# Key projection of the last channel block moved into the value matmul, and prompt logits for later batches folded into the score matmul

A Trainium2 kernel in Tile, reviewed for correctness before it was run.

## The reference

~~~python
import numpy as np
import jax
import jax.numpy as jnp
def _softmax(x, axis=-1):
    return jax.nn.softmax(x, axis=axis)
def _gelu(x):
    return jax.nn.gelu(x, approximate=True)
def _silu(x):
    return jax.nn.silu(x)
def _sigmoid(x):
    return jax.nn.sigmoid(x)
def _layernorm(x, axis=-1, eps=1e-05):
    m = jnp.mean(x, axis=axis, keepdims=True)
    v = jnp.var(x, axis=axis, keepdims=True)
    return (x - m) / jnp.sqrt(v + eps)
def _scatter_add(tgt, idx, src, axis=0):
    return tgt.at[idx].add(src)
def _segment_sum(src, seg, n):
    return jax.ops.segment_sum(src, seg, n)
kernel_name = 'mk_xattn_seq_d1_seqx_r4_088bf2'
def setup_inputs(seed: int=0):
    np.random.seed(seed)
    _w = jnp.asarray
    def _rec_inputs():
        import jax
        import jax.numpy as jnp
        _rk = jax.random.key(seed)
        x = -0.000719 + 1.001 * jax.random.normal(jax.random.fold_in(_rk, 1), (8, 112, 320), jnp.float32)
        _lenS = 112 - jax.random.randint(jax.random.fold_in(_rk, 7), (8,), 0, max(1, 112 // 4) + 1, jnp.int32)
        _lenS2 = 375 - jax.random.randint(jax.random.fold_in(_rk, 8), (8,), 0, max(1, 375 // 4) + 1, jnp.int32)
        _ctx_2048P = jax.random.normal(jax.random.fold_in(_rk, 11), (8, 16, 512), jnp.float32)
        _ctx_2048c = jax.random.dirichlet(jax.random.fold_in(_rk, 511), 0.3 * jnp.ones((16,), jnp.float32), (8, 375))
        _ctx_2048t = jnp.einsum('bsk,bkd->bsd', _ctx_2048c, _ctx_2048P)
        _ctx_2048t = _ctx_2048t * jax.lax.rsqrt(jnp.mean(jnp.square(_ctx_2048t)) + 1e-12) * 0.953939
        ctx_2048 = 0.00257118 + 0.99863 * (_ctx_2048t + 0.3 * jax.random.normal(jax.random.fold_in(_rk, 611), (8, 375, 512), jnp.float32))
        fside_S_0 = jax.random.uniform(jax.random.fold_in(_rk, 12), (112,), jnp.float32, 0.0, 0.999706)
        return (x, ctx_2048, fside_S_0)
    x, ctx_2048, fside_S_0 = _rec_inputs()
    def _L0_xattn_setup():
        import jax, jax.numpy as jnp
        import numpy as np
        HEADS = 20
        NUM_TOKENS = 4
        IP_SCALE = 1.0
        SEM_SCALE = 0.5
        RESCALE = 1.0
        EPS = 1e-12
        def _l2norm(x, axis=-1):
            n = jnp.sqrt(jnp.sum(x * x, axis=axis, keepdims=True))
            return x / jnp.maximum(n, EPS)
        key = jax.random.key(seed)
        ks = jax.random.split(key, 10)
        B, S, C = (2, 256, 320)
        T, E = (81, 512)
        inp = {'hidden_states': jax.random.normal(ks[0], (B, S, C), jnp.float32), 'encoder_hidden_states': jax.random.normal(ks[1], (B, T, E), jnp.float32), 'spatial_mask': jax.random.uniform(ks[2], (S,), jnp.float32), 'W_q': jax.random.normal(ks[3], (C, C), jnp.float32) * C ** (-0.5), 'W_k': jax.random.normal(ks[4], (E, C), jnp.float32) * E ** (-0.5), 'W_v': jax.random.normal(ks[5], (E, C), jnp.float32) * E ** (-0.5), 'W_k_ip': jax.random.normal(ks[6], (E, C), jnp.float32) * E ** (-0.5), 'W_v_ip': jax.random.normal(ks[7], (E, C), jnp.float32) * E ** (-0.5), 'W_out': jax.random.normal(ks[8], (C, C), jnp.float32) * C ** (-0.5), 'b_out': jnp.zeros((C,), jnp.float32)}
        return inp
    _L0_xattn_all = _L0_xattn_setup()
    _L0_xattn_in = {k: v for k, v in _L0_xattn_all.items() if k in ('W_q', 'W_k', 'W_v', 'W_k_ip', 'W_v_ip', 'W_out', 'b_out')}
    del _L0_xattn_all
    return {'x': x, 'ctx_2048': ctx_2048, 'fside_S_0': fside_S_0, 'L0_xattn_W_q': _L0_xattn_in['W_q'], 'L0_xattn_W_k': _L0_xattn_in['W_k'], 'L0_xattn_W_v': _L0_xattn_in['W_v'], 'L0_xattn_W_k_ip': _L0_xattn_in['W_k_ip'], 'L0_xattn_W_v_ip': _L0_xattn_in['W_v_ip'], 'L0_xattn_W_out': _L0_xattn_in['W_out'], 'L0_xattn_b_out': _L0_xattn_in['b_out']}
def reference(x, ctx_2048, fside_S_0, L0_xattn_W_q, L0_xattn_W_k, L0_xattn_W_v, L0_xattn_W_k_ip, L0_xattn_W_v_ip, L0_xattn_W_out, L0_xattn_b_out):
    import jax
    import jax.numpy as jnp
    def _L0_xattn_ref(hidden_states, encoder_hidden_states, spatial_mask, W_q, W_k, W_v, W_k_ip, W_v_ip, W_out, b_out):
        import jax, jax.numpy as jnp
        import numpy as np
        HEADS = 20
        NUM_TOKENS = 4
        IP_SCALE = 1.0
        SEM_SCALE = 0.5
        RESCALE = 1.0
        EPS = 1e-12
        def _l2norm(x, axis=-1):
            n = jnp.sqrt(jnp.sum(x * x, axis=axis, keepdims=True))
            return x / jnp.maximum(n, EPS)
        B, S, C = hidden_states.shape
        H = HEADS
        Dh = C // H
        attn_scale = Dh ** (-0.5)
        residual = hidden_states
        text_ehs = encoder_hidden_states[:, :-NUM_TOKENS]
        ip_ehs = encoder_hidden_states[:, -NUM_TOKENS:]
        def heads(x):
            return x.reshape(B, -1, H, Dh).transpose(0, 2, 1, 3)
        q = heads(hidden_states @ W_q)
        k_t = heads(text_ehs @ W_k)
        v_t = heads(text_ehs @ W_v)
        scores_t = jnp.einsum('bhsd,bhtd->bhst', q, k_t) * attn_scale
        probs_t = jax.nn.softmax(scores_t, axis=-1)
        text_out = jnp.einsum('bhst,bhtd->bhsd', probs_t, v_t)
        text_out = text_out.transpose(0, 2, 1, 3).reshape(B, S, C)
        k_ip = heads(ip_ehs @ W_k_ip)
        v_ip = heads(ip_ehs @ W_v_ip)
        attn_scores = jnp.einsum('bhsd,bhnd->bhsn', q, k_ip) * attn_scale
        qsem = jnp.einsum('bhst,bte->bhse', probs_t, text_ehs)
        qsem = _l2norm(qsem)
        ip_n = _l2norm(ip_ehs)
        sem = jnp.einsum('bhse,bne->bhsn', qsem, ip_n)
        sem = jax.lax.stop_gradient(sem)
        fused = attn_scores + SEM_SCALE * sem
        probs_ip = jax.nn.softmax(fused, axis=-1)
        probs_ip = probs_ip * spatial_mask[None, None, :, None]
        ip_out = jnp.einsum('bhsn,bhnd->bhsd', probs_ip, v_ip)
        ip_out = ip_out.transpose(0, 2, 1, 3).reshape(B, S, C)
        out = text_out + IP_SCALE * ip_out
        out = out @ W_out + b_out
        out = out + residual
        return out / RESCALE
    x = _L0_xattn_ref(x, ctx_2048, fside_S_0, L0_xattn_W_q, L0_xattn_W_k, L0_xattn_W_v, L0_xattn_W_k_ip, L0_xattn_W_v_ip, L0_xattn_W_out, L0_xattn_b_out)
    return x
_drawn_inputs = setup_inputs
def setup_inputs(seed=0):
    import zlib
    import numpy as np
    out = dict(_drawn_inputs(seed))
    spreads = {'L0_xattn_b_out': (0.0, 0.1)}
    factors = {}
    for name, (base, spread) in spreads.items():
        noise = np.random.default_rng([zlib.crc32(name.encode()), seed]).standard_normal(out[name].shape)
        drawn = base * np.exp(spread * noise) if base else spread * noise
        out[name] = jnp.asarray(drawn.astype(out[name].dtype))
    for name, factor in factors.items():
        out[name] = (out[name] * factor).astype(out[name].dtype)
    return out
~~~

## The kernel before

This version passed the check below.

~~~python
from contextlib import ExitStack
import concourse.bass as bass
import concourse.tile as tile
from concourse import mybir
from concourse.masks import make_identity
from concourse._compat import with_exitstack
F32 = mybir.dt.float32
AF = mybir.ActivationFunctionType
ALU = mybir.AluOpType
AX = mybir.AxisListType
HEADS = 20
NIP = 4
SEM_SCALE = 0.5
EPS = 1e-12
@with_exitstack
def kernel_body(
    ctx: ExitStack,
    tc: tile.TileContext,
    x: bass.AP,
    ehs: bass.AP,
    smask: bass.AP,
    w_q: bass.AP,
    w_k: bass.AP,
    w_v: bass.AP,
    w_k_ip: bass.AP,
    w_v_ip: bass.AP,
    w_out: bass.AP,
    b_out: bass.AP,
    out: bass.AP,
):
    nc = tc.nc
    P = 128
    B, S, C = x.shape
    T, E = ehs.shape[1:]
    H = HEADS
    D = C // H
    TT = T - NIP
    NT = (T + P - 1) // P
    TP = NT * P
    NE = E // P
    HC = P // D
    NC = (C + P - 1) // P
    CP = NC * P
    RG = 32
    HN = H * NIP
    VW = NIP + 1 + D
    UW = TT + VW
    UV = UW - D
    SCALE = D ** -0.5
    N = B * NIP
    GROUP = 4
    NG = H // GROUP
    BLK = TP // RG
    QN = P // RG
    WC = [UW - c * P for c in range(NT)]
    OFF = [QN * sum(WC[:c]) for c in range(NT)]
    UCOL = QN * sum(WC)
    GCOL = [sum(UV - k * P for k in range(c)) for c in range(NT + 1)]
    assert (H, D, NC, NT, P) == (20, 16, 3, 3, 128) and RG == 2 * D
    groups = [[i * HC + 2 * a + r for a in range(GROUP)] for i in range(2) for r in range(2)]
    groups.append([2 * HC + a for a in range(GROUP)])
    const = ctx.enter_context(tc.tile_pool(name="const", bufs=1))
    io = ctx.enter_context(tc.tile_pool(name="io", bufs=2))
    work = ctx.enter_context(tc.tile_pool(name="work", bufs=2))
    small = ctx.enter_context(tc.tile_pool(name="small", bufs=3))
    dram = ctx.enter_context(tc.tile_pool(name="dram", bufs=2, space=bass.MemoryType.DRAM))
    ps_qd = ctx.enter_context(tc.tile_pool(name="ps_qd", bufs=4, space=bass.MemoryType.PSUM))
    ps_sc = ctx.enter_context(tc.tile_pool(name="ps_sc", bufs=2, space=bass.MemoryType.PSUM))
    ps_mm = ctx.enter_context(tc.tile_pool(name="ps_mm", bufs=2, space=bass.MemoryType.PSUM))
    def bank(name, spare=False):
        if spare:
            return ps_sc.tile([P, 512], F32, tag="sc", name=name)
        return ps_mm.tile([P, 512], F32, tag="mm", name=name)
    engines = {mybir.EngineType.PE, mybir.EngineType.SP, mybir.EngineType.DVE}
    ctx.enter_context(tc.manual_schedule(engines=engines))
    prologue = ctx.enter_context(ExitStack())
    prologue.enter_context(tc.manual_schedule())
    x_sb = const.tile([S, B, C], F32, tag="x_sb", name="x_sb")
    wq_sb = const.tile([P, NC, CP], F32, tag="wq_sb", name="wq_sb")
    wk_sb = const.tile([P, NE, CP], F32, tag="wk_sb", name="wk_sb")
    wv_sb = const.tile([P, NE, C], F32, tag="wv_sb", name="wv_sb")
    wip = work.tile([P, UCOL], F32, tag="u", name="wip")
    wkip_sb = wip[:, : NE * CP].rearrange("p (e f) -> p e f", f=CP)
    wvip_sb = wip[:, NE * CP : NE * (CP + C)].rearrange("p (e f) -> p e f", f=C)
    wo_sb = const.tile([P, NC, C], F32, tag="wo_sb", name="wo_sb")
    ip_sb = const.tile([N, E], F32, tag="ip_sb", name="ip_sb")
    sm_sb = const.tile([S, 1], F32, tag="sm_sb", name="sm_sb")
    bias_sb = const.tile([S, C], F32, tag="bias_sb", name="bias_sb")
    FULL = C // P
    REST = C - FULL * P
    def load_channels(eng, t, w):
        eng.dma_start(t[:, :FULL, :C], w[: FULL * P, :].rearrange("(i p) f -> p i f", p=P))
        eng.dma_start(t[:REST, FULL, :C], w[FULL * P :, :])
    def load_embed(eng, t, w):
        eng.dma_start(t[:, :, :C], w.rearrange("(e p) f -> p e f", p=P))
    def spread(eng, t):
        v = t[:, :, FULL * P :].rearrange("p k (a r d) -> p k a r d", r=2, d=D)
        for a in (3, 2, 1):
            eng.tensor_copy(v[:, :, a, 0, :], v[:, :, a // 2, a % 2, :])
        eng.memset(v[:, :, :, 1, :], 0.0)
    def load_ctx(b):
        ct = io.tile([P, NT, E], F32, tag="ct", name=f"ct_{b}")
        for c in range(NT):
            rows = min(P, T - c * P)
            some = rows - rows % 16
            nc.sync.dma_start(ct[:some, c, :], ehs[b, c * P : c * P + some, :])
            if some < rows:
                nc.sync.dma_start(ct[some:rows, c, :], ehs[b, c * P + some : c * P + rows, :])
        return ct
    loaded = {0: load_ctx(0)}
    nc.scalar.dma_start(ip_sb, ehs[:, TT:, :])
    nc.scalar.dma_start(x_sb[:, 0, :], x[0])
    load_channels(nc.scalar, wq_sb, w_q)
    load_embed(nc.sync, wk_sb, w_k)
    wv_in = work.tile([P, BLK, P], F32, tag="xgT", name="wv_in")
    wv_in = wv_in.rearrange("p j k -> p (j k)")[:, : NE * C].rearrange("p (e f) -> p e f", f=C)
    load_embed(nc.sync, wv_in, w_v)
    ident = const.tile([P, P], F32, tag="ident", name="ident")
    make_identity(nc, ident)
    nc.gpsimd.memset(wq_sb[REST:, FULL, :], 0.0)
    half = const.tile([P, P], F32, tag="half", name="half")
    nc.gpsimd.memset(half, 1.0)
    for q in range(QN):
        nc.gpsimd.memset(half[q * RG : (q + 1) * RG, q * RG : (q + 1) * RG], 0.5)
    hmask = const.tile([P, HC], F32, tag="hmask", name="hmask")
    nc.vector.tensor_reduce(
        hmask, ident.rearrange("p (h d) -> p h d", d=D), AX.X, ALU.add
    )
    nc.vector.tensor_scalar_mul(hmask, hmask, SCALE)
    emask = const.tile([P, 2], F32, tag="emask", name="emask")
    nc.vector.tensor_reduce(
        emask, hmask.rearrange("p (g r) -> p r g", r=2), AX.X, ALU.add
    )
    ug = const.tile([P, GCOL[NT]], F32, tag="ug", name="ug")
    for c in range(NT):
        nc.gpsimd.memset(ug[:, GCOL[c + 1] - 1 : GCOL[c + 1]], 1.0)
    NX = 2
    x_ring = []
    for i in range(NX):
        xt = const.tile([P, QN, TP], F32, tag=f"xg_{i}", name=f"xg_{i}")
        nc.gpsimd.memset(xt, 0.0)
        x_ring.append(xt)
    attn_ring = []
    for i in range(2):
        attn_ring.append(const.tile([S, CP], F32, tag=f"attn_{i}", name=f"attn_{i}"))
    def more_constants():
        nc.gpsimd.memset(wo_sb[REST:, FULL, :], 0.0)
        for at in attn_ring:
            nc.gpsimd.memset(at[:, C:], 0.0)
    ipT = const.tile([P, NE, N], F32, tag="ipT", name="ipT")
    ipnT = const.tile([P, NE, N], F32, tag="ipnT", name="ipnT")
    kipb = const.tile([P, NC, B, HC, NIP], F32, tag="kipb", name="kipb")
    vipd = dram.tile([N, C], F32, tag="vipd", name="vipd", bufs=1)
    def order_values():
        wv_by = wv_sb.rearrange("p e (a g d) -> p e a g d", g=NG, d=D)
        for i in range(FULL):
            nc.vector.tensor_copy(
                wv_by[:, :, :, 2 * i : 2 * i + 2, :],
                wv_in[:, :, i * P : (i + 1) * P].rearrange("p e (a r d) -> p e a r d", r=2, d=D),
            )
        nc.vector.tensor_copy(
            wv_by[:, :, :, 2 * FULL, :],
            wv_in[:, :, FULL * P :].rearrange("p e (a d) -> p e a d", d=D),
        )
    def normalised_prompts():
        sq = work.tile([N, E], F32, tag="ipn", name="ipsq", bufs=1)
        ss = small.tile([N, 1], F32, tag="ipss", name="ipss", bufs=1)
        nc.vector.tensor_tensor_reduce(
            out=sq, in0=ip_sb, in1=ip_sb, scale=1.0, scalar=0.0, op0=ALU.mult, op1=ALU.add,
            accum_out=ss,
        )
        nc.vector.tensor_scalar_max(ss, ss, EPS * EPS)
        rn = small.tile([N, 1], F32, tag="iprn", name="iprn", bufs=1)
        nc.scalar.activation(rn, ss, AF.Sqrt)
        nc.vector.reciprocal(rn, rn)
        ipn = work.tile([N, E], F32, tag="ipn", name="ipn", bufs=1)
        nc.vector.tensor_scalar(ipn, ip_sb, rn, 0.5, op0=ALU.mult, op1=ALU.mult)
        yield
        for src, dst, n in ((ipn, ipnT, "n"), (ip_sb, ipT, "r")):
            ps = bank(f"ps_ipT{n}")
            for e in range(NE):
                nc.tensor.transpose(
                    ps[:, e * N : (e + 1) * N], src[:, e * P : (e + 1) * P], ident[:N, :N]
                )
            nc.vector.tensor_copy(
                dst, ps[:, : NE * N].rearrange("p (e n) -> p e n", n=N)
            )
        yield
    def prompt_projections():
        for i in range(NC):
            ps = bank(f"ps_kip{i}")
            for e in range(NE):
                nc.tensor.matmul(
                    ps[:, :N],
                    wkip_sb[:, e, i * P : (i + 1) * P],
                    ipT[:, e, :],
                    start=(e == 0),
                    stop=(e == NE - 1),
                )
            kip = work.tile([P, N], F32, tag="kip", name=f"kip_{i}")
            nc.scalar.copy(kip, ps[:, :N])
            nc.vector.tensor_tensor(
                kipb[:, i],
                kip.rearrange("p (b n) -> p b n", n=NIP).unsqueeze(2).to_broadcast([P, B, HC, NIP]),
                hmask.unsqueeze(1).unsqueeze(3).to_broadcast([P, B, HC, NIP]),
                ALU.mult,
            )
            yield
        ps = bank("ps_vip")
        for e in range(NE):
            nc.tensor.matmul(
                ps[:N, :C], ipT[:, e, :], wvip_sb[:, e, :], start=(e == 0), stop=(e == NE - 1)
            )
        vip = work.tile([N, C], F32, tag="vip", name="vip", bufs=1)
        nc.scalar.copy(vip, ps[:N, :C])
        yield
        nc.sync.dma_start(vipd, vip)
        yield
    queries = {}
    pairs = [[0]] + [list(range(b, min(b + 2, B))) for b in range(1, B, 2)]
    def project_queries(bs):
        n = len(bs)
        xT = work.tile([P, NC, 2 * S], F32, tag="xT", name=f"xT_{bs[0]}", bufs=1)
        qT = work.tile([P, NC, 2 * S], F32, tag="qT", name=f"qT_{bs[0]}", bufs=2)
        qm = work.tile([P, NC, 2, 2 * S], F32, tag="qm", name=f"qm_{bs[0]}", bufs=2)
        for j, b in enumerate(bs):
            queries[b] = (qT, qm, j)
        nc.gpsimd.memset(xT[REST:, FULL, :], 0.0)
        for i in range(NC):
            cn = min(P, C - i * P)
            ps = bank(f"ps_x_{bs[0]}_{i}", spare=bs[0] > 1 and i == 0)
            for j, b in enumerate(bs):
                nc.tensor.transpose(
                    ps[:cn, j * S : (j + 1) * S], x_sb[:, b, i * P : i * P + cn], ident[:S, :S]
                )
            nc.scalar.copy(xT[:cn, i, : n * S], ps[:cn, : n * S])
            yield
        for i in range(NC):
            ps = bank(f"ps_q_{bs[0]}_{i}")
            for j in range(NC):
                nc.tensor.matmul(
                    ps[:, : n * S],
                    wq_sb[:, j, i * P : (i + 1) * P],
                    xT[:, j, : n * S],
                    start=(j == 0),
                    stop=(j == NC - 1),
                )
            for r in range(2 if i < FULL else 1):
                nc.vector.tensor_scalar_mul(
                    qm[:, i, r, : n * S], ps[:, : n * S], emask[:, r : r + 1]
                )
            nc.scalar.copy(qT[:, i, : n * S], ps[:, : n * S])
            yield
    st = {}
    def load_next(b):
        if 2 <= b < B:
            loaded[b] = load_ctx(b)
    def begin(b):
        s = st[b] = dict(ct=loaded.pop(b))
        s["ctxT"] = work.tile([P, NE, TP], F32, tag="ctxT", name=f"ctxT_{b}")
        nc.gpsimd.memset(s["ctxT"][:, :, T:], 0.0)
        s["kT"] = work.tile([P, NC, TT], F32, tag="kT", name=f"kT_{b}")
        s["ud"] = dram.tile([P, GCOL[NT]], F32, tag="ud", name=f"ud_{b}")
        s["vext"] = work.tile([P, NT, GROUP, NG, D], F32, tag="vext", name=f"vext_{b}", bufs=1)
        s["vd"] = dram.tile([TP, C], F32, tag="vd", name=f"vd_{b}")
        s["u"] = work.tile([P, UCOL], F32, tag="u", name=f"u_{b}")
        s["vr"] = work.tile([P, BLK, NG, D], F32, tag="vr", name=f"vr_{b}")
        s["ipl"] = work.tile([S, H, NIP], F32, tag="ipl", name=f"ipl_{b}")
        s["ss"] = work.tile([S, H], F32, tag="ss", name=f"ss_{b}")
        s["pvs"] = work.tile([S, H, VW], F32, tag="pvs", name=f"pvs_{b}")
        s["vip"] = work.tile([S, NIP, H, D], F32, tag="vipb", name=f"vip_{b}")
    def region(b, c):
        w = WC[c]
        return st[b]["u"][:, OFF[c] : OFF[c] + QN * w].rearrange("p (q w) -> p q w", w=w)
    def transposed_context(b):
        begin(b)
        s = st[b]
        ct, ctxT = s["ct"], s["ctxT"]
        for c in range(NT):
            rows = min(P, TT - c * P)
            ps = bank(f"ps_c_{b}_{c}", spare=b > 1 and c == 2)
            for e in range(NE):
                nc.tensor.transpose(
                    ps[:, e * P : e * P + rows],
                    ct[:rows, c, e * P : (e + 1) * P],
                    ident[:rows, :rows],
                )
            o = ctxT[:, :, c * P : c * P + rows]
            i = ps.rearrange("p (e t) -> p e t", t=P)[:, :, :rows]
            if c % 2 and b < 2:
                nc.vector.tensor_copy(o, i)
            else:
                nc.scalar.copy(o, i)
            yield
    def gram(b):
        ctxT = st[b]["ctxT"]
        nc.gpsimd.tensor_copy(ctxT[:, :, TT:T], ipnT[:, :, b * NIP : (b + 1) * NIP])
        for c in range(NT):
            t0 = c * P
            k = min(P, TT - t0)
            ps = bank(f"ps_g_{b}_{c}")
            for e in range(NE):
                nc.tensor.matmul(
                    ps[:, : T - t0],
                    ctxT[:, e, t0 : t0 + P],
                    ctxT[:, e, t0:T],
                    start=(e == 0),
                    stop=(e == NE - 1),
                )
            g = ug[:, GCOL[c] : GCOL[c] + T - t0]
            nc.scalar.mul(g, ps[:, : T - t0], 2.0)
            nc.gpsimd.tensor_tensor(g[:, :k], g[:, :k], half[:, :k], ALU.mult)
            yield
    def gram_to_dram(b, c0=0, c1=NT):
        cols = slice(GCOL[c0], GCOL[c1])
        nc.sync.dma_start(st[b]["ud"][:, cols], ug[:, cols])
    def gram_to_groups(b, chunks):
        s = st[b]
        for c in chunks:
            for a in range(GROUP):
                nc.sync.dma_start(
                    region(b, c)[a * RG : (a + 1) * RG, :, : UV - c * P],
                    s["ud"][:, GCOL[c] : GCOL[c + 1]].rearrange("(q i) t -> i q t", i=RG),
                )
    def keys(b):
        s = st[b]
        for i in range(NC):
            ps = bank(f"ps_k_{b}_{i}")
            for e in range(NE):
                nc.tensor.matmul(
                    ps[:, :TT],
                    wk_sb[:, e, i * P : (i + 1) * P],
                    s["ctxT"][:, e, :TT],
                    start=(e == 0),
                    stop=(e == NE - 1),
                )
            nc.scalar.copy(s["kT"][:, i, :], ps[:, :TT])
            yield
    def values(b):
        s = st[b]
        ctxT, vext = s["ctxT"], s["vext"]
        for c in range(NT):
            ps = bank(f"ps_v_{b}_{c}")
            for e in range(NE):
                nc.tensor.matmul(
                    ps[:, :C],
                    ctxT[:, e, c * P : (c + 1) * P],
                    wv_sb[:, e, :],
                    start=(e == 0),
                    stop=(e == NE - 1),
                )
            nc.scalar.copy(vext[:, c].rearrange("p a g d -> p (a g d)"), ps[:, :C])
            yield
    def values_to_dram(b, eng):
        eng.dma_start(
            st[b]["vd"].rearrange("(c p) x -> p c x", p=P),
            st[b]["vext"].rearrange("p c a g d -> p c (a g d)"),
        )
    def values_to_groups(b, eng):
        s = st[b]
        w = NG * D
        for a in range(GROUP):
            eng.dma_start(
                s["vr"][a * RG : (a + 1) * RG].rearrange("p j g d -> p j (g d)"),
                s["vd"][:, a * w : (a + 1) * w].rearrange("(j i) x -> i j x", i=RG),
            )
    def prompt_values(b):
        nc.sync.dma_start(
            st[b]["vip"].rearrange("p n h d -> p (n h d)"),
            vipd[b * NIP : (b + 1) * NIP, :].rearrange("n c -> (n c)").partition_broadcast(S),
        )
    def placed(b, g):
        s = st[b]
        for c in range(NT):
            nc.gpsimd.tensor_copy(
                region(b, c)[:, :, UV - c * P :], s["vr"][:, c * QN : (c + 1) * QN, g, :]
            )
    def prompt_logits(b):
        s = st[b]
        qT, _, j = queries[b]
        ps = bank(f"ps_ip_{b}")
        for i in range(NC):
            heads = slice(0, HC, 1) if i < FULL else slice(0, HC, 2)
            hn = min(HC, H - i * HC)
            nc.tensor.matmul(
                ps[:S, i * HC * NIP : (i * HC + hn) * NIP],
                qT[:, i, j * S : (j + 1) * S],
                kipb[:, i, b, heads, :],
                start=True,
                stop=True,
            )
        nc.scalar.copy(s["ipl"], ps[:S, :HN].rearrange("p (h n) -> p h n", n=NIP))
        yield
    def scores(b, g, a):
        s = st[b]
        _, qm, j = queries[b]
        i, r = g // 2, g % 2
        ps = ps_sc.tile([P, 512], F32, tag="sc", name=f"ps_s_{b}_{g}_{a}")
        nc.tensor.matmul(
            ps[:S, :TT],
            qm[a * RG : (a + 1) * RG, i, r, j * S : (j + 1) * S],
            s["kT"][a * RG : (a + 1) * RG, i, :],
            start=True,
            stop=True,
        )
        s["sc", g, a] = ps
    def probabilities(b, g, a):
        s = st[b]
        ps = s.pop(("sc", g, a))
        nmx = small.tile([S, 1], F32, tag="nmx", name=f"nmx_{b}_{g}_{a}", bufs=4)
        nc.vector.tensor_reduce(nmx, ps[:S, :TT], AX.X, ALU.max, negate=True)
        if a == 0:
            s["p", g] = work.tile([S, GROUP, TT], F32, tag="p", name=f"p_{b}_{g}", bufs=3)
        p = s["p", g][:, a, :]
        nc.scalar.activation(p, ps[:S, :TT], AF.Exp, bias=nmx)
        xg = x_ring[(b * NG + g) % NX]
        nc.sync.dma_start(
            xg[a * RG : a * RG + S // QN, :, :TT], p
        )
    def transposed(b, g):
        xg = x_ring[(b * NG + g) % NX]
        xT = work.tile([P, BLK, P], F32, tag="xgT", name=f"xgT_{b}_{g}")
        nc.vector.transpose(
            xT.rearrange("p j (k q) -> p q j k", q=QN),
            xg.rearrange("p q (j k) -> p q j k", k=RG),
        )
        st[b]["xT", g] = xT
    def multiplied(b, g):
        s = st[b]
        xT = s.pop(("xT", g))
        banks = []
        for a in range(GROUP):
            if b == B - 1 and (g * GROUP + a) % 6 >= 4:
                banks.append(bank(f"ps_qd_{b}_{g}_{a}"))
            else:
                banks.append(ps_qd.tile([P, 512], F32, tag="qd", name=f"ps_qd_{b}_{g}_{a}"))
        for j in range(BLK):
            c, q = j // QN, j % QN
            for a in range(GROUP):
                nc.tensor.matmul(
                    banks[a][:S, j * RG : UW],
                    xT[a * RG : (a + 1) * RG, j, :S],
                    region(b, c)[a * RG : (a + 1) * RG, q, q * RG :],
                    start=(j == 0),
                    stop=(j == BLK - 1),
                )
            yield
        s["qd", g] = banks
    def reduced(b, g):
        s = st[b]
        for a, (h, ps) in enumerate(zip(groups[g], s.pop(("qd", g)))):
            nc.scalar.copy(s["pvs"][:, h, :], ps[:S, TT:UW])
            junk = small.tile([S, TT], F32, tag="junk", name=f"junk_{b}_{h}", bufs=1)
            nc.vector.tensor_tensor_reduce(
                out=junk,
                in0=ps[:S, :TT],
                in1=s["p", g][:, a, :],
                scale=1.0,
                scalar=0.0,
                op0=ALU.mult,
                op1=ALU.add,
                accum_out=s["ss"][:, h : h + 1],
            )
        del s["p", g]
    def finish(b, heads=(0, H), eng=None, late=False):
        s = st[b]
        eng = eng or nc.gpsimd
        h0, h1 = heads
        n = h1 - h0
        part = slice(h0, h1)
        def sm(name):
            return small.tile([S, H], F32, tag=name, name=f"{name}_{b}_{h0}", bufs=2)[:, :n]
        def sm4(name):
            return small.tile([S, H, NIP], F32, tag=name, name=f"{name}_{b}_{h0}", bufs=2)[:, :n]
        def over_ip(t):
            return t.unsqueeze(2).to_broadcast([S, n, NIP])
        pvs = s["pvs"][:, part]
        if not late:
            s["xb"] = work.tile([S, C], F32, tag="xb", name=f"xb_{b}", bufs=1)
            nc.gpsimd.tensor_tensor(s["xb"], x_sb[:, b, :], bias_sb, ALU.add)
        z = sm("z")
        nc.vector.tensor_copy(z, pvs[:, :, NIP])
        z2 = sm("z2")
        nc.vector.scalar_tensor_tensor(z2, z, EPS * EPS, z, ALU.mult, ALU.mult)
        rn = sm("rn")
        nc.vector.tensor_tensor(rn, s["ss"][:, part], z2, ALU.max)
        nc.scalar.activation(rn, rn, AF.Sqrt)
        nc.vector.reciprocal(rn, rn)
        zr = sm("zr")
        nc.vector.reciprocal(zr, z)
        attn = attn_ring[b % 2]
        ah = attn[:, :C].rearrange("p (h d) -> p h d", d=D)[:, part]
        eng.tensor_tensor(
            ah, pvs[:, :, NIP + 1 :], zr.unsqueeze(2).to_broadcast([S, n, D]), ALU.mult
        )
        fu = sm4("fu")
        nc.vector.tensor_tensor(fu, pvs[:, :, :NIP], over_ip(rn), ALU.mult)
        nc.vector.scalar_tensor_tensor(fu, fu, SEM_SCALE, s["ipl"][:, part], ALU.mult, ALU.add)
        mx = sm("mx")
        nc.vector.tensor_reduce(mx, fu, AX.X, ALU.max)
        nc.vector.tensor_tensor(fu, fu, over_ip(mx), ALU.subtract)
        ex = sm4("ex")
        nc.scalar.activation(ex, fu, AF.Exp)
        yield
        sx = sm("sx")
        nc.vector.tensor_reduce(sx, ex, AX.X, ALU.add)
        rx = sm("rx")
        nc.vector.reciprocal(rx, sx)
        nc.vector.tensor_scalar_mul(rx, rx, sm_sb)
        w = sm4("w")
        nc.vector.tensor_tensor(w, ex, over_ip(rx), ALU.mult)
        wv = work.tile([S, NIP, H, D], F32, tag="wv", name=f"wv_{b}_{h0}", bufs=1)[:, :, :n]
        eng.tensor_tensor(
            wv,
            s["vip"][:, :, part],
            w.rearrange("p h n -> p n h").unsqueeze(3).to_broadcast([S, NIP, n, D]),
            ALU.mult,
        )
        eng.tensor_tensor(wv[:, :2], wv[:, :2], wv[:, 2:], ALU.add)
        eng.tensor_tensor(ah, ah, wv[:, 0], ALU.add)
        eng.tensor_tensor(ah, ah, wv[:, 1], ALU.add)
        yield
        i0, i1 = h0 * D // P, -(-h1 * D // P)
        ps = bank(f"ps_a_{b}_{h0}")
        for i in range(i0, i1):
            nc.tensor.transpose(
                ps[:, i * S : (i + 1) * S], attn[:, i * P : (i + 1) * P], ident[:S, :S]
            )
        aT = work.tile([P, NC, S], F32, tag="aT", name=f"aT_{b}_{h0}")
        nc.scalar.copy(
            aT[:, i0:i1], ps[:, i0 * S : i1 * S].rearrange("p (i s) -> p i s", s=S)
        )
        yield
        if not late:
            s["o"] = bank(f"ps_o_{b}", spare=b < B - 1)
        ps = s["o"]
        for i in range(i0, i1):
            nc.tensor.matmul(
                ps[:S, :C], aT[:, i, :], wo_sb[:, i, :], start=(i == 0), stop=(i == NC - 1)
            )
        if h1 < H:
            yield
            return
        ob = work.tile([S, C], F32, tag="ob", name=f"ob_{b}", bufs=1)
        nc.vector.tensor_tensor(ob, ps[:S, :C], s["xb"], ALU.add)
        yield
        nc.sync.dma_start(out[b], ob)
        del st[b]
        yield
    def drain(*gens):
        for gen in gens:
            for _ in gen:
                pass
    LEAD = 2
    steps = [(b, g) for b in range(B) for g in range(NG)]
    gens = {}
    def run(key, make, pieces=1):
        if key not in gens:
            gens[key] = make()
        for _ in range(pieces):
            next(gens[key], None)
    def between(b, g):
        nb = b + 1
        new = nb < B
        later = [bs for bs in pairs if bs[0] == (nb if b == 0 else nb + 1)]
        if g == 0:
            if b == 0:
                run(("pp",), None)
            if new:
                run(("g", nb), lambda: gram(nb), 3)
            if b > 0:
                run(("f", b - 1), lambda: finish(b - 1))
        if g == 1:
            if new:
                run(("v", nb), lambda: values(nb), 2)
            run(("t", b), lambda: prompt_logits(b))
            if b > 0:
                run(("f", b - 1), None)
        if g == 2 and new:
            run(("v", nb), None)
            run(("k", nb), lambda: keys(nb))
        if g == 3:
            if new:
                run(("k", nb), None, 2)
            if b > 0:
                run(("f", b - 1), None)
        if g == 4:
            if nb + 1 < B:
                run(("c", nb + 1), lambda: transposed_context(nb + 1), 3)
            if b > 0:
                run(("f", b - 1), None)
        if b == 0 and g in (1, 2) or b > 0 and g == 4:
            for bs in later:
                run(("q", bs[0]), lambda: project_queries(bs), 3 if b == 0 else 6)
    prompts = normalised_prompts()
    context = transposed_context(0)
    products = gram(0)
    next(prompts)
    next(context)
    next(context)
    next(prompts)
    next(context)
    order_values()
    for c in range(NT):
        next(products)
        gram_to_dram(0, c, c + 1)
    load_embed(nc.sync, wkip_sb, w_k_ip)
    loaded[1] = load_ctx(1)
    spread(nc.gpsimd, wq_sb)
    spread(nc.gpsimd, wk_sb)
    drain(project_queries(pairs[0]))
    run(("k", 0), lambda: keys(0))
    gram_to_groups(0, range(NT))
    for a in (0, 1):
        scores(0, 0, a)
        probabilities(0, 0, a)
    run(("v", 0), lambda: values(0))
    for a in (2, 3):
        scores(0, 0, a)
        probabilities(0, 0, a)
    run(("v", 0), None, 2)
    values_to_dram(0, nc.scalar)
    for a in (0, 1):
        scores(0, 1, a)
        probabilities(0, 1, a)
    run(("k", 0), None)
    for a in (2, 3):
        scores(0, 1, a)
        probabilities(0, 1, a)
    values_to_groups(0, nc.scalar)
    transposed(0, 0)
    run(("k", 0), None)
    spread(nc.gpsimd, wkip_sb)
    load_embed(nc.sync, wvip_sb, w_v_ip)
    nc.sync.dma_start(x_sb[:, 1:5, :], x[1:5].rearrange("b s c -> s b c"))
    load_channels(nc.sync, wo_sb, w_out)
    nc.sync.dma_start(sm_sb, smask.unsqueeze(1))
    nc.sync.dma_start(bias_sb, b_out.partition_broadcast(S))
    nc.sync.dma_start(x_sb[:, 5:, :], x[5:].rearrange("b s c -> s b c"))
    drain(transposed_context(1))
    run(("pp",), prompt_projections, 3)
    placed(0, 0)
    more_constants()
    prologue.close()
    for n, (b, g) in enumerate(steps):
        coming = steps[n + LEAD] if n + LEAD < len(steps) else None
        for j, _ in enumerate(multiplied(b, g)):
            at = {0: (0, 1), 4: (2, 3)}.get(j, ())
            for a in at if coming else ():
                scores(*coming, a)
                probabilities(*coming, a)
            if j == 2 and n + 1 < len(steps):
                transposed(*steps[n + 1])
        reduced(b, g)
        if n + 1 < len(steps):
            placed(*steps[n + 1])
        new = b + 1 < B
        if g == 0 and b > 1:
            run(("f", b - 2), None)
        if new:
            if g == 1:
                gram_to_dram(b + 1)
                load_next(b + 2)
            elif g == 2:
                gram_to_groups(b + 1, (0, 1))
            elif g == 3:
                gram_to_groups(b + 1, (2,))
                values_to_dram(b + 1, nc.sync)
        if g == 1 and b == 0:
            run(("pp",), None)
        if g == 2:
            prompt_values(b)
        between(b, g)
        if g == 3 and new:
            values_to_groups(b + 1, nc.sync)
        if g == 3 and not new:
            first = finish(b, (0, FULL * HC))
            next(first)
            next(first)
    run(("f", B - 2), None)
    drain(first)
    drain(finish(B - 1, (FULL * HC, H), nc.vector, late=True))
_INS = [
    "x",
    "ctx_2048",
    "fside_S_0",
    "L0_xattn_W_q",
    "L0_xattn_W_k",
    "L0_xattn_W_v",
    "L0_xattn_W_k_ip",
    "L0_xattn_W_v_ip",
    "L0_xattn_W_out",
    "L0_xattn_b_out",
]
_OUTS = [((8, 112, 320), "float32")]
def kernel(**inputs):
    import numpy as _np
    import concourse.bacc as _bacc
    import concourse.tile as _tile
    from concourse import mybir as _mybir
    from concourse.bass_utils import run_bass_kernel_spmd as _run
    nc = _bacc.Bacc("TRN2", target_bir_lowering=False, num_devices=1)
    arrays, args = {}, []
    for name in _INS:
        a = _np.ascontiguousarray(inputs[name])
        arrays[f"in_{name}_dram"] = a
        args.append(
            nc.dram_tensor(
                f"in_{name}_dram", a.shape, _mybir.dt.from_np(a.dtype), kind="ExternalInput"
            ).ap()
        )
    for i, (shape, dtype) in enumerate(_OUTS):
        dt = _mybir.dt.from_np(_np.dtype(dtype))
        args.append(nc.dram_tensor(f"out_{i}_dram", shape, dt, kind="ExternalOutput").ap())
    with _tile.TileContext(nc) as tc:
        kernel_body(tc, *args)
    r = _run(nc, [arrays], core_ids=[0])
    got = tuple(r.results[0][f"out_{i}_dram"] for i in range(len(_OUTS)))
    return got[0]
~~~

## The change

The change removes TensorE work. The 64 key channels of heads 16 to 19 become extra columns of the value matmul, and each context chunk is then transposed into the layout that `kT` needs, replacing a third full key projection. For every batch after the first, the four prompt keys are appended to `kT`, so that one score matmul gives the text logits and the prompt logits together. The separate `prompt_logits` pass remains only for batch 0, and `qT` and `kipb` shrink to match.

~~~diff
--- before.py
+++ after.py
@@ -40,8 +40,10 @@
     NE = E // P
     HC = P // D
     NC = (C + P - 1) // P
     CP = NC * P
+    FULL = C // P
+    REST = C - FULL * P
     RG = 32
     HN = H * NIP
     VW = NIP + 1 + D
     UW = TT + VW
@@ -77,18 +79,16 @@
     prologue.enter_context(tc.manual_schedule())
     x_sb = const.tile([S, B, C], F32, tag="x_sb", name="x_sb")
     wq_sb = const.tile([P, NC, CP], F32, tag="wq_sb", name="wq_sb")
     wk_sb = const.tile([P, NE, CP], F32, tag="wk_sb", name="wk_sb")
-    wv_sb = const.tile([P, NE, C], F32, tag="wv_sb", name="wv_sb")
+    wv_sb = const.tile([P, NE, C + REST], F32, tag="wv_sb", name="wv_sb")
     wip = work.tile([P, UCOL], F32, tag="u", name="wip")
     wkip_sb = wip[:, : NE * CP].rearrange("p (e f) -> p e f", f=CP)
     wvip_sb = wip[:, NE * CP : NE * (CP + C)].rearrange("p (e f) -> p e f", f=C)
     wo_sb = const.tile([P, NC, C], F32, tag="wo_sb", name="wo_sb")
     ip_sb = const.tile([N, E], F32, tag="ip_sb", name="ip_sb")
     sm_sb = const.tile([S, 1], F32, tag="sm_sb", name="sm_sb")
     bias_sb = const.tile([S, C], F32, tag="bias_sb", name="bias_sb")
-    FULL = C // P
-    REST = C - FULL * P
     def load_channels(eng, t, w):
         eng.dma_start(t[:, :FULL, :C], w[: FULL * P, :].rearrange("(i p) f -> p i f", p=P))
         eng.dma_start(t[:REST, FULL, :C], w[FULL * P :, :])
     def load_embed(eng, t, w):
@@ -142,18 +142,22 @@
         x_ring.append(xt)
     attn_ring = []
     for i in range(2):
         attn_ring.append(const.tile([S, CP], F32, tag=f"attn_{i}", name=f"attn_{i}"))
+    k3_ring = []
+    for i in range(2):
+        k3_ring.append(const.tile([P, NT, GROUP, 2, D], F32, tag=f"k3_{i}", name=f"k3_{i}"))
     def more_constants():
         nc.gpsimd.memset(wo_sb[REST:, FULL, :], 0.0)
         for at in attn_ring:
             nc.gpsimd.memset(at[:, C:], 0.0)
     ipT = const.tile([P, NE, N], F32, tag="ipT", name="ipT")
     ipnT = const.tile([P, NE, N], F32, tag="ipnT", name="ipnT")
-    kipb = const.tile([P, NC, B, HC, NIP], F32, tag="kipb", name="kipb")
+    kip_sb = const.tile([P, NC, N], F32, tag="kip_sb", name="kip_sb")
+    kipb = const.tile([P, NC, HC, NIP], F32, tag="kipb", name="kipb")
     vipd = dram.tile([N, C], F32, tag="vipd", name="vipd", bufs=1)
     def order_values():
-        wv_by = wv_sb.rearrange("p e (a g d) -> p e a g d", g=NG, d=D)
+        wv_by = wv_sb[:, :, :C].rearrange("p e (a g d) -> p e a g d", g=NG, d=D)
         for i in range(FULL):
             nc.vector.tensor_copy(
                 wv_by[:, :, :, 2 * i : 2 * i + 2, :],
                 wv_in[:, :, i * P : (i + 1) * P].rearrange("p e (a r d) -> p e a r d", r=2, d=D),
@@ -161,8 +165,10 @@
         nc.vector.tensor_copy(
             wv_by[:, :, :, 2 * FULL, :],
             wv_in[:, :, FULL * P :].rearrange("p e (a d) -> p e a d", d=D),
         )
+    def last_keys():
+        nc.gpsimd.tensor_copy(wv_sb[:, :, C:], wk_sb[:, :, FULL * P : C])
     def normalised_prompts():
         sq = work.tile([N, E], F32, tag="ipn", name="ipsq", bufs=1)
         ss = small.tile([N, 1], F32, tag="ipss", name="ipss", bufs=1)
         nc.vector.tensor_tensor_reduce(
@@ -196,17 +202,16 @@
                     ipT[:, e, :],
                     start=(e == 0),
                     stop=(e == NE - 1),
                 )
-            kip = work.tile([P, N], F32, tag="kip", name=f"kip_{i}")
-            nc.scalar.copy(kip, ps[:, :N])
-            nc.vector.tensor_tensor(
-                kipb[:, i],
-                kip.rearrange("p (b n) -> p b n", n=NIP).unsqueeze(2).to_broadcast([P, B, HC, NIP]),
-                hmask.unsqueeze(1).unsqueeze(3).to_broadcast([P, B, HC, NIP]),
-                ALU.mult,
-            )
-            yield
+            nc.scalar.copy(kip_sb[:, i], ps[:, :N])
+            yield
+        nc.vector.tensor_tensor(
+            kipb,
+            kip_sb[:, :, :NIP].unsqueeze(2).to_broadcast([P, NC, HC, NIP]),
+            hmask.unsqueeze(1).unsqueeze(3).to_broadcast([P, NC, HC, NIP]),
+            ALU.mult,
+        )
         ps = bank("ps_vip")
         for e in range(NE):
             nc.tensor.matmul(
                 ps[:N, :C], ipT[:, e, :], wvip_sb[:, e, :], start=(e == 0), stop=(e == NE - 1)
@@ -220,9 +225,9 @@
     pairs = [[0]] + [list(range(b, min(b + 2, B))) for b in range(1, B, 2)]
     def project_queries(bs):
         n = len(bs)
         xT = work.tile([P, NC, 2 * S], F32, tag="xT", name=f"xT_{bs[0]}", bufs=1)
-        qT = work.tile([P, NC, 2 * S], F32, tag="qT", name=f"qT_{bs[0]}", bufs=2)
+        qT = work.tile([P, NC, S], F32, tag="qT", name="qT", bufs=1) if bs[0] == 0 else None
         qm = work.tile([P, NC, 2, 2 * S], F32, tag="qm", name=f"qm_{bs[0]}", bufs=2)
         for j, b in enumerate(bs):
             queries[b] = (qT, qm, j)
         nc.gpsimd.memset(xT[REST:, FULL, :], 0.0)
@@ -248,9 +253,10 @@
             for r in range(2 if i < FULL else 1):
                 nc.vector.tensor_scalar_mul(
                     qm[:, i, r, : n * S], ps[:, : n * S], emask[:, r : r + 1]
                 )
-            nc.scalar.copy(qT[:, i, : n * S], ps[:, : n * S])
+            if qT is not None:
+                nc.scalar.copy(qT[:, i, :], ps[:, :S])
             yield
     st = {}
     def load_next(b):
         if 2 <= b < B:
@@ -258,11 +264,11 @@
     def begin(b):
         s = st[b] = dict(ct=loaded.pop(b))
         s["ctxT"] = work.tile([P, NE, TP], F32, tag="ctxT", name=f"ctxT_{b}")
         nc.gpsimd.memset(s["ctxT"][:, :, T:], 0.0)
-        s["kT"] = work.tile([P, NC, TT], F32, tag="kT", name=f"kT_{b}")
+        s["kT"] = work.tile([P, NC, T], F32, tag="kT", name=f"kT_{b}")
         s["ud"] = dram.tile([P, GCOL[NT]], F32, tag="ud", name=f"ud_{b}")
-        s["vext"] = work.tile([P, NT, GROUP, NG, D], F32, tag="vext", name=f"vext_{b}", bufs=1)
+        s["vext"] = work.tile([P, NT, C + REST], F32, tag="vext", name=f"vext_{b}", bufs=1)
         s["vd"] = dram.tile([TP, C], F32, tag="vd", name=f"vd_{b}")
         s["u"] = work.tile([P, UCOL], F32, tag="u", name=f"u_{b}")
         s["vr"] = work.tile([P, BLK, NG, D], F32, tag="vr", name=f"vr_{b}")
         s["ipl"] = work.tile([S, H, NIP], F32, tag="ipl", name=f"ipl_{b}")
@@ -323,9 +329,11 @@
                     s["ud"][:, GCOL[c] : GCOL[c + 1]].rearrange("(q i) t -> i q t", i=RG),
                 )
     def keys(b):
         s = st[b]
-        for i in range(NC):
+        if b > 0:
+            nc.gpsimd.tensor_copy(s["kT"][:, :, TT:], kip_sb[:, :, b * NIP : (b + 1) * NIP])
+        for i in range(FULL):
             ps = bank(f"ps_k_{b}_{i}")
             for e in range(NE):
                 nc.tensor.matmul(
                     ps[:, :TT],
@@ -333,29 +341,45 @@
                     s["ctxT"][:, e, :TT],
                     start=(e == 0),
                     stop=(e == NE - 1),
                 )
-            nc.scalar.copy(s["kT"][:, i, :], ps[:, :TT])
-            yield
+            nc.scalar.copy(s["kT"][:, i, :TT], ps[:, :TT])
+            yield
+        k3 = k3_ring[b % 2]
+        ps = bank(f"ps_k_{b}_{FULL}")
+        for c in range(NT):
+            rows = min(P, TT - c * P)
+            nc.tensor.transpose(
+                ps[:, c * P : c * P + rows],
+                k3[:rows, c].rearrange("p a r d -> p (a r d)"),
+                ident[:rows, :rows],
+            )
+        nc.scalar.copy(s["kT"][:, FULL, :TT], ps[:, :TT])
+        yield
     def values(b):
         s = st[b]
         ctxT, vext = s["ctxT"], s["vext"]
         for c in range(NT):
             ps = bank(f"ps_v_{b}_{c}")
             for e in range(NE):
                 nc.tensor.matmul(
-                    ps[:, :C],
+                    ps[:, : C + REST],
                     ctxT[:, e, c * P : (c + 1) * P],
                     wv_sb[:, e, :],
                     start=(e == 0),
                     stop=(e == NE - 1),
                 )
-            nc.scalar.copy(vext[:, c].rearrange("p a g d -> p (a g d)"), ps[:, :C])
+            nc.scalar.copy(vext[:, c], ps[:, : C + REST])
+            if c == NT - 1:
+                nc.gpsimd.tensor_copy(
+                    k3_ring[b % 2][:, :, :, 0, :],
+                    vext[:, :, C:].rearrange("p c (a d) -> p c a d", d=D),
+                )
             yield
     def values_to_dram(b, eng):
         eng.dma_start(
             st[b]["vd"].rearrange("(c p) x -> p c x", p=P),
-            st[b]["vext"].rearrange("p c a g d -> p c (a g d)"),
+            st[b]["vext"][:, :, :C],
         )
     def values_to_groups(b, eng):
         s = st[b]
         w = NG * D
@@ -376,17 +400,17 @@
                 region(b, c)[:, :, UV - c * P :], s["vr"][:, c * QN : (c + 1) * QN, g, :]
             )
     def prompt_logits(b):
         s = st[b]
-        qT, _, j = queries[b]
+        qT = queries[b][0]
         ps = bank(f"ps_ip_{b}")
         for i in range(NC):
             heads = slice(0, HC, 1) if i < FULL else slice(0, HC, 2)
             hn = min(HC, H - i * HC)
             nc.tensor.matmul(
                 ps[:S, i * HC * NIP : (i * HC + hn) * NIP],
-                qT[:, i, j * S : (j + 1) * S],
-                kipb[:, i, b, heads, :],
+                qT[:, i, :],
+                kipb[:, i, heads, :],
                 start=True,
                 stop=True,
             )
         nc.scalar.copy(s["ipl"], ps[:S, :HN].rearrange("p (h n) -> p h n", n=NIP))
@@ -395,12 +419,13 @@
         s = st[b]
         _, qm, j = queries[b]
         i, r = g // 2, g % 2
         ps = ps_sc.tile([P, 512], F32, tag="sc", name=f"ps_s_{b}_{g}_{a}")
+        cols = T if b > 0 else TT
         nc.tensor.matmul(
-            ps[:S, :TT],
+            ps[:S, :cols],
             qm[a * RG : (a + 1) * RG, i, r, j * S : (j + 1) * S],
-            s["kT"][a * RG : (a + 1) * RG, i, :],
+            s["kT"][a * RG : (a + 1) * RG, i, :cols],
             start=True,
             stop=True,
         )
         s["sc", g, a] = ps
@@ -412,8 +437,10 @@
         if a == 0:
             s["p", g] = work.tile([S, GROUP, TT], F32, tag="p", name=f"p_{b}_{g}", bufs=3)
         p = s["p", g][:, a, :]
         nc.scalar.activation(p, ps[:S, :TT], AF.Exp, bias=nmx)
+        if b > 0:
+            nc.scalar.copy(s["ipl"][:, groups[g][a], :], ps[:S, TT:T])
         xg = x_ring[(b * NG + g) % NX]
         nc.sync.dma_start(
             xg[a * RG : a * RG + S // QN, :, :TT], p
         )
@@ -572,9 +599,10 @@
                 run(("f", b - 1), lambda: finish(b - 1))
         if g == 1:
             if new:
                 run(("v", nb), lambda: values(nb), 2)
-            run(("t", b), lambda: prompt_logits(b))
+            if b == 0:
+                run(("t", b), lambda: prompt_logits(b))
             if b > 0:
                 run(("f", b - 1), None)
         if g == 2 and new:
             run(("v", nb), None)
@@ -606,9 +634,11 @@
         gram_to_dram(0, c, c + 1)
     load_embed(nc.sync, wkip_sb, w_k_ip)
     loaded[1] = load_ctx(1)
     spread(nc.gpsimd, wq_sb)
-    spread(nc.gpsimd, wk_sb)
+    last_keys()
+    for k3 in k3_ring:
+        nc.gpsimd.memset(k3[:, :, :, 1, :], 0.0)
     drain(project_queries(pairs[0]))
     run(("k", 0), lambda: keys(0))
     gram_to_groups(0, range(NT))
     for a in (0, 1):
~~~

## The check

The check is the build for the chip, then a run in the instruction-level simulator with its race detector on. The run must end, and the outputs must be finite and agree with the reference within bounds. The ways it can end:

A. it passes
B. a data race: two accesses to the same memory (SBUF, PSUM or DRAM) that nothing orders, a PSUM bank conflict among them
C. a semaphore race: a wait that different increments can meet, or an increment or clear that is not ordered with a wait and can change what the wait sees
D. deadlock or hang: instructions wait on each other for ever, whether the build finds the cycle, the simulator stops, or the run times out
E. NaN or inf turns up in an output or on the way
F. wrong values: finite, but they differ from the reference by more than the check allows
G. a read of memory that was never written or still holds another tile's data, or an access out of bounds
H. the build refuses the kernel: no space, an operand or instruction that the hardware rules do not allow, or a check of the builder such as low-precision accumulation
I. the chip stops the program with an error

## The review, before the run

Constants: S=112, C=320, T=375, TT=371, FULL=2, REST=64, NT=3, NG=5, LEAD=2.

**Key block order (highest risk).** `keys` now reads `k3_ring[b % 2]`, which `values` fills only in its third piece.
- Prologue: `run(("v", 0), None, 2)` finishes values before the third `run(("k", 0), None)`.
- Main loop: values(nb) runs two pieces at g=1 and the third at g=2, just before keys piece 1. The k3 transposes come in the second of the two pieces at g=3.
- The write therefore always precedes the read in code order, and Tile orders GpSimd against PE.
- Ring reuse is two batches apart, and those reads are already traced.

**Uninitialised reads.**
- The r=1 half of both k3 tiles is memset in the prologue. The r=0 half is copied for all 128 partitions and all three chunks.
- `vext[:, c]` is written whole, 384 columns. `ctxT` is complete by then: T: is memset, and TT:T comes from `gram`.
- The transposes cover 128+128+115 = 371 columns, exactly what `ps[:, :TT]` reads.
- Batch 0 leaves `kT` columns 371:375 unwritten, but `cols = T if b > 0 else TT` never reads them.
- `wk_sb` columns 320:384 are now unwritten. Only columns :256 (`range(FULL)`) and 256:320 (`last_keys`) are read.

**Layout.**
- `last_keys` takes unspread columns (a d). The copy puts them at (a, 0, d), so the transpose places head 16+a at partition 32a, as the old spread weights did.
- `wq_sb` and `wkip_sb` are still spread, so they agree.
- `values_to_dram` takes `[:, :, :C]`, still in (a g d) order.

**Folded prompt logits.**
- `qm` holds q times `emask`, which carries SCALE and selects head parity. Its product with unmasked `kip_sb` over 32 rows is the scaled logit of `groups[g][a]`, the index used for the `ipl` write.
- The maximum and the exp stay on :TT.
- `kip_sb` is complete after the three prologue pieces.
- `keys(b)` piece 1 writes the prompt columns of all three blocks at (b-1,2). scores(b,0) follows at (b-1,3).
- Block 1 is first needed at (b,0) and block 2 at (b,2). Both are ready at (b-1,3).

**Batch 0 path.** `kipb` is now written in the fourth prompt piece, at between(0,0). `prompt_logits(0)` reads it at between(0,1). Columns :NIP are batch 0, and `qT` exists only for that pair.

**Slots.**
- `ipl` (two slots): `ipl(b)` is first written at (b-1,3). `ipl(b-2)` is last read by the first piece of `finish(b-2)` at between(b-1,0). For b=1, `ipl(0)` was already first written at (0,1).
- `kT` (two slots): the predecessor's last score is at (b-2,2), before the new first write at (b-1,2).
- `vext` (one slot): the last reader is `values_to_dram` at g=3, and the next batch writes at the following g=1.
- No new first write waits on an access later in code order, so no slot cycle appears.

**PSUM.** Pools still total 4+2+2 = 8 banks. The widest new outputs are 384 and 375 columns, within 512. The ACT copy of `ps[:S, TT:T]` shares a bank with the DVE maximum. That matters because the Trainium skill's PSUM page counts even read against read as a collision. Tile serialises same-bank pairs within a tensor, and `reduced` already had ACT and DVE reading one bank.

**Space.** By my count the old kernel used about 209.4 KB of roughly 213 KB per partition, so this had to be checked.
- Added: wv_sb +1024, k3 +3072, vext +768, kip_sb +384, kT about +64 to 100.
- Removed: kipb -2688, qT -4032, kip -256.
- Net is about -1.6 KB, so it fits.

**Operand shapes.** `wv_by` no longer merges e with a, since the strides are 384 and 80. It still has three free dims once r and d merge, and the existing `kipb` and `wv` operations already use three. DMA sides match at [128,3,320]. GpSimd touches only SBUF.

**Numerics.** All arithmetic stays fp32. Moving the key columns into another matmul leaves their K order unchanged, and the transposes only move data.

Least trusted: the new `nc.scalar.copy(s["ipl"][:, groups[g][a], :], ps[:S, TT:T])`. ACT is not manually scheduled in the main loop, so this line rests on Tile's same-bank ordering and on the earlier first write of `ipl`.

A 90%, B 2%, C 1%, D 2%, E 1%, F 2%, G 1%, H 1%, I 0%.

Forecast: A.

## The result

The version passed the check. It also gave the right result on a Trainium2 chip.

## An earlier try

An earlier version of this change read memory that it had not written, or went out of bounds:

~~~text
RuntimeError: Attempt to read data for sbuf tensor kip_sb_134 (id: 30) accessed memory that's uninitialized
~~~

From that version to this one:

~~~diff
--- before.py
+++ after.py
@@ -266,8 +266,6 @@
         s["ctxT"] = work.tile([P, NE, TP], F32, tag="ctxT", name=f"ctxT_{b}")
         nc.gpsimd.memset(s["ctxT"][:, :, T:], 0.0)
         s["kT"] = work.tile([P, NC, T], F32, tag="kT", name=f"kT_{b}")
-        if b > 0:
-            nc.gpsimd.tensor_copy(s["kT"][:, :, TT:], kip_sb[:, :, b * NIP : (b + 1) * NIP])
         s["ud"] = dram.tile([P, GCOL[NT]], F32, tag="ud", name=f"ud_{b}")
         s["vext"] = work.tile([P, NT, C + REST], F32, tag="vext", name=f"vext_{b}", bufs=1)
         s["vd"] = dram.tile([TP, C], F32, tag="vd", name=f"vd_{b}")
@@ -332,6 +330,8 @@
                 )
     def keys(b):
         s = st[b]
+        if b > 0:
+            nc.gpsimd.tensor_copy(s["kT"][:, :, TT:], kip_sb[:, :, b * NIP : (b + 1) * NIP])
         for i in range(FULL):
             ps = bank(f"ps_k_{b}_{i}")
             for e in range(NE):
~~~

## Which parts matter

Each of these was run through the same check:

- the change without its part at lines 44 to 90 (from `RG = 32`) of the kernel before: was refused by the build ("AssertionError: tensor_copy free size mismatch: AP[0] has 0 elements per partition, AP[1] has 256 elements per partition /   line 746, in kernel: kernel_body(tc, *args) /   line 638, in kernel_body: last_keys()")
- the change without its part at lines 224 to 264 (from `qT = work.tile([P, NC, 2 * S], F32, tag="qT", name=f"qT_{bs[0]}", bufs`) of the kernel before: was refused by the build ("AssertionError: tensor_copy free size mismatch: AP[0] has 320 elements per partition, AP[1] has 384 elements per partition /   line 745, in kernel: kernel_body(tc, *args) /   line 646, in kernel_body: run(("v", 0), lambda: values(0))")
- the change without its part at lines 399 to 610 (from `nc.tensor.matmul(`) of the kernel before: was refused by the build ("AssertionError: matmul output free dimension mismatch: expected 375 (rhs free dimension), but got 371 /   line 740, in kernel: kernel_body(tc, *args) /   line 639, in kernel_body: scores(0, 0, a)")

## Why

The new data paths each depend on a write coming earlier in program order than its read. Tile orders a read after a write that stands before it in the code. It cannot help a read that stands before its only write.

**Prompt keys into `kT`.** This place is decided by a run.
- The earlier try put `nc.gpsimd.tensor_copy(s["kT"][:, :, TT:], kip_sb[:, :, b * NIP : (b + 1) * NIP])` in `begin(b)`, which the first piece of `transposed_context(b)` calls.
- For batch 1 that happens in `drain(transposed_context(1))`. The next statement, `run(("pp",), prompt_projections, 3)`, is the one that first writes `kip_sb`. The simulator therefore reported uninitialised `kip_sb`.
- In this version the same copy opens `keys(b)`. Its first piece runs in `between` at (b-1, 2), so for batch 1 at (0, 2), after the prologue has written all three blocks.
- The copy is still early enough. With `LEAD = 2`, the first score of batch b is issued during step (b-1, 3). Tile orders that matmul after the GpSimd copy.
- Batch 0 never has these columns written, and `cols = T if b > 0 else TT` keeps its scores away from them. Widening the batch 0 read would give an unwritten read (not run).

**Last key block.**
- `values(nb)` runs two pieces at g = 1 and its third, which fills `k3_ring[b % 2]`, at g = 2. The transposes that read it are in the third piece of `keys(nb)`, reached at g = 3.
- Block 2 is first scored at step (nb, 2). Moving the last value piece behind the third key piece would read an unfilled or stale ring tile (not run).

**Padding and order of the key columns.**
- `last_keys()` takes columns 256 to 319 of `wk_sb` as loaded, because `spread(nc.gpsimd, wk_sb)` is gone. Keeping that spread ahead of the copy would put zeros and the wrong heads into the 64 columns (not run).
- The copy into `[:, :, :, 0, :]` puts head 16+a at row 32a, where the spread `wq_sb` puts its query. The r = 1 rows come from the memset of `k3[:, :, :, 1, :]`.

**Logits from the score matmul.**
- `qm` already carries SCALE and selects the head parity through `emask`, so `kip_sb` needs no mask.
- The maximum and the exponential still stop at `:TT`. The four extra columns go only to `s["ipl"][:, groups[g][a], :]`, so the text softmax is unchanged.
- The score bank is released only after the new ACT copy as well as the older readers.
- `ipl(b)` is first written at step (b-1, 3). `ipl(b-2)` is last read in the first piece of its `finish`, at (b-1, 0), so the two slots suffice.

**Widths that must agree.** The three runs with a part left out were all refused by the build.
- With the old `wv_sb`, `last_keys()` had a target of 0 elements against 256.
- With the old `vext`, the value copy had 320 against 384.
- With the old score call, the output had 371 columns against 375.

These runs show that the parts depend on each other's shapes. They stop before simulation, so they say nothing about ordering or values.

**Not settled.** No run that reached simulation removed the k3 memset, the order of value and key pieces, or the slot counts. Those rest on reading the code. No timing is shown, so the gain in TensorE work is unmeasured here.

## On a chip

The check counts a PSUM bank conflict as a race and reported none. That matters on silicon: the Trainium skill's PSUM page says colliding accesses, two reads included, raise an error and mostly return wrong data, and the new ACT copy shares its bank with the VectorE maximum. Here a Trainium2 run gave the right result, which agrees with Tile serialising that pair. One run does not cover other conditions, and nothing shown speaks to speed.

## The review in hindsight

The forecast was right. The deciding step was "`kip_sb` is complete after the three prologue pieces", joined to "`keys(b)` piece 1 writes the prompt columns of all three blocks at (b-1,2)". That is the ordering on which the earlier try failed, and the review placed both ends by step instead of trusting the helper names.

The review ranked `k3_ring` as the highest risk and named the ACT copy into `ipl` as least trusted. The run that failed was of another version, on the GpSimd copy out of `kip_sb`, so it does not show that ranking to be wrong. One weakness remains: the review gave "about 209.4 KB" for the old kernel without its terms. The change of about -1.6 KB is itemised and adds up, and it is enough on its own, since the old version had built.

## What to carry to other kernels

When a kernel runs its work in generator pieces, find the statement that first advances each piece before moving a copy into it. A setup helper for batch 1 can run in the prologue ahead of the producer of its operand, and dependency tracking cannot repair a read that precedes its only write. When a tile is widened to carry extra columns, follow the new width through every producer and consumer, and check that a trip which leaves those columns unwritten also leaves them unread.
